# A change to a kernel

A Trainium2 kernel in Tile. Each change is traced through the code before it is run; then its result is given, and at the end why.

## The inputs

From the reference program:

~~~python
kernel_name = 'mk_decoder_postln_d1_seqx_r4_0f63d9'
~~~

The reference program's inputs, by name, type and shape:

~~~text
x: float32 [4, 512, 512]
ctx_1024: float32 [4, 512, 256]
L0_attn_Wq: float32 [512, 512]
L0_attn_Wk: float32 [512, 512]
L0_attn_Wv: float32 [512, 512]
L0_attn_Wo: float32 [512, 512]
L0_attn_rms_w: float32 [512]
L0_xattn_in_proj_w: float32 [512, 256]
L0_xattn_conv_w: float32 [512, 1, 4]
L0_xattn_conv_b: float32 [512]
L0_xattn_x_proj_w: float32 [48, 512]
L0_xattn_dt_proj_w: float32 [512, 16]
L0_xattn_dt_proj_b: float32 [512]
L0_xattn_A_log: float32 [512, 16]
L0_xattn_D: float32 [512]
L0_ffn_router_weight: float32 [64, 512]
L0_ffn_gate_up_proj: float32 [64, 512, 384]
L0_ffn_down_proj: float32 [64, 192, 512]
~~~

## The kernel

This version passes the check below. Parts that the changes do not touch are left out, as marked.

~~~python
from contextlib import ExitStack
import concourse.bass as bass
import concourse.tile as tile
from concourse import mybir
from concourse.bass import IndirectOffsetOnAxis
from concourse._compat import with_exitstack
F32 = mybir.dt.float32
F32R = mybir.dt.float32r
BF16 = mybir.dt.bfloat16
I32 = mybir.dt.int32
AF = mybir.ActivationFunctionType
ALU = mybir.AluOpType
PSUM = bass.MemoryType.PSUM
DRAM = bass.MemoryType.DRAM
B, T, E = 4, 512, 512
H, D = 16, 32
P = 128
NT = T // P
NK = E // P
DM = 256
NS = 16
NE = 64
CAP = 256
NTOK = B * T
FI = 192
ROWS = NTOK + CAP
XW = E + NE
# ... lines 28 to 38 stand in the diff
@with_exitstack
def kernel_body(ctx: ExitStack, tc: tile.TileContext, i: dict, out: bass.AP):
    nc = tc.nc
    def pool(name, bufs=1, space=None, stack=ctx):
        if space is None:
            return stack.enter_context(tc.tile_pool(name=name, bufs=bufs))
        return stack.enter_context(tc.tile_pool(name=name, bufs=bufs, space=space))
    dram = pool("dram", 1, DRAM)
    cp = pool("const")
    xext = dram.tile([ROWS, XW], F32, name="xext")
    ya = dram.tile([ROWS, E], F32, name="ya")
    slot_ids = dram.tile([NSLOT, 1], I32, name="slot_ids")
    ident = cp.tile([P, P], F32, name="ident")
    nc.sync.dma_start(ident, i["c_ident"])
    ph1 = ExitStack()
# ... lines 54 to 68 stand in the diff
def unordered(tc, writes, x):
    for w in writes[1:]:
        tc.declare_no_dep(x.ins, w.ins, reason="rows differ")
    after(tc, x, writes[0])
# ... lines 73 to 83 stand in the diff
    w1 = pool("w1", 1, stack=st)
    sb = pool("sb1", 1, stack=st)
    ps = pool("ps1", 1, PSUM, stack=st)
    dram = pool("dram1", 1, DRAM, stack=st)
    xdram = dram.tile([B, NS, T], F32, name="xdram")
    def mm(name):
        return ps.tile([P, 512], F32, tag="mm", name=name, bufs=2)
    def ma(name):
        return ps.tile([P, 512], F32, tag="ma", name=name, bufs=1)
    turnn = [0]
    def mp(name, first=False):
        turnn[0] += 1
        if first and turnn[0] % 3:
            return ps.tile([P, 512], F32, tag="st", name=name, bufs=2)
        return ps.tile([P, 512], F32, tag="mp", name=name, bufs=1)
    ctxs = {}
    def load_ctx(b):
        for h in range(2):
            c = sb.tile([P, NT, P], F32, tag="ctx", name="ctx", bufs=CTXB)
            nc.sync.dma_start(c, i["ctx_1024"][b, :, h * P : (h + 1) * P].rearrange("(t p) e -> p t e", p=P))
            ctxs[b, h] = c
    def mf(name):
        return ps.tile([P, 512], F32, tag="mf", name=name, bufs=1)
# ... lines 107 to 110 left out
    def wsplit(name, src):
        hi = w1.tile([P, NK, E], F32R, name=name + "h")
        lo = w1.tile([P, NK, E], F32R, name=name + "l")
        for k in range(0, NK, 2):
            raw = sb.tile([P, NK, SEG], F32, tag="db", name="raw", bufs=RING)
            raw = raw.rearrange("p k l -> p (k l)")[:, 0 : 2 * E].rearrange("p (k e) -> p k e", k=2)
            nc.sync.dma_start(raw, src[:, k : k + 2, :])
            nc.scalar.copy(hi[:, k : k + 2, :], raw)
            nc.gpsimd.tensor_tensor(lo[:, k : k + 2, :], raw, hi[:, k : k + 2, :].bitcast(F32), ALU.subtract)
        return hi, lo
    eps = w1.tile([P, 1], F32, name="eps")
    nc.vector.memset(eps, 1e-5)
    l1pb = w1.tile([P, 1], F32, name="l1pb")
    nc.vector.memset(l1pb, L1P[1])
    l1pt = w1.tile([P, 1], F32, name="l1pt")
    nc.vector.memset(l1pt, 200.0)
    ones1 = w1.tile([P, 1], F32, name="ones1")
    nc.vector.memset(ones1, 1.0)
    winT = w1.tile([P, 2, E], F32, name="winT")
    xpT = w1.tile([P, NK, 48], F32, name="xpT")
    rtT = w1.tile([P, NK, NE], F32, name="rtT")
    dtwS = w1.tile([80, E], F32R, name="dtwS")
    dtS = w1.tile([80, T], F32R, name="dtS")
    nc.gpsimd.memset(dtwS.bitcast(F32), 0.0)
    nc.gpsimd.memset(dtS.bitcast(F32), 0.0)
    def layernorm(dst, src, tmp, ssum, tag):
# ... lines 137 to 161 stand in the diff
        def proj(dst, w):
            n = 0
            for xj, wj in ((xh, w[0]), (xh, w[1]), (xl, w[0])):
# ... lines 165 to 174 stand in the diff
            pr = pq4[:, :, :, 0:8]
            m2 = sb.tile([P, H, 2, 8], F32, tag="m2", name="m2", bufs=1)
            cb = cosT[:, t : t + 1, :].rearrange("p o (j d) -> p o j d", j=2).to_broadcast([P, H, 2, 8])
# ... lines 178 to 188 stand in the diff
        qr, kr = rot
# ... lines 190 to 195 stand in the diff
        if t > 0:
            qTd = sb.tile([P, E], F32, tag="qTd", name="qTd", bufs=2)
            nc.vector.tensor_tensor(qTd, pt, qdec.rearrange("p g c -> p (g c)"), ALU.mult)
        yield
# ... lines 200 to 205 stand in the diff
            k3 = kr.rearrange("p (h d) -> p h d", h=H)
            nc.gpsimd.tensor_tensor(k3, k3, kdec.rearrange("p (h o) -> p h o", o=1).to_broadcast([P, H, 32]), ALU.mult)
        qkvs[b, t] = (qT, qTd, kT, kr, v)
        yield
    def attn_b(b, t):
# ... lines 211 to 239 stand in the diff
                kv = sb.tile([P, NK, P], F32, tag="kv", name="kv", bufs=1)
                nc.vector.tensor_tensor(kv, pk3, bdb, ALU.mult)
                kvs[b] = kv
            else:
                nkv = sb.tile([P, E], F32, tag="sm", name="nkv", bufs=2).rearrange("p (g c) -> p g c", g=NK)
# ... lines 245 to 268 stand in the diff
    def prep(b):
        ctxT = sb.tile([P, 2, T], F32, tag="ctxT", name="ctxT", bufs=1)
        if b > 0:
            load_ctx(b)
        for h in range(2):
            c = ctxs.pop((b, h))
# ... lines 275 to 310 stand in the diff
        yield
    halves = {}
    def prep_half(b, h):
        u = us[b]
        cols = slice(h * HL, (h + 1) * HL)
        dt = sb.tile([P, NK, HL], F32, tag="dt", name="dt", bufs=2)
        dtu = sb.tile([P, NK, HL], F32, tag="dtu", name="dtu", bufs=2)
        for k in range(0, NK, 2):
# ... lines 319 to 325 stand in the diff
        for t in (2 * h, 2 * h + 1):
# ... lines 327 to 335 stand in the diff
            if t % 2:
                halves[b, h] = (dt, dtu, acc)
            yield
    def softplus(dst, src, k):
        ax = sb.tile([P, 2, HL], F32, tag="ax", name="ax", bufs=1)
        e = sb.tile([P, 2, HL], F32, tag="e", name="e", bufs=1)
        pl = sb.tile([P, 2, HL], F32, tag="pl", name="pl", bufs=1)
        mk = sb.tile([P, 2, HL], mybir.dt.uint8, tag="mk", name="mk", bufs=1)
# ... lines 344 to 363 stand in the diff
    convw = wtile("convw", [P, NK, 4], i["L0_xattn_conv_w"].rearrange("(k p) o w -> p k (o w)", p=P), nc.scalar)
    convb = wtile("convb", [P, NK], i["L0_xattn_conv_b"].rearrange("(k p) -> p k", p=P))
    xpw = sb.tile([48, E], F32, tag="qT", name="xpw", bufs=2)
    nc.scalar.dma_start(xpw, i["L0_xattn_x_proj_w"])
    dtw = sb.tile([P, NK, 16], F32, tag="kT", name="dtw", bufs=2)
    nc.sync.dma_start(dtw, i["L0_xattn_dt_proj_w"].rearrange("(k p) n -> p k n", p=P))
    dtb = wtile("dtb", [P, NK], i["L0_xattn_dt_proj_b"].rearrange("(k p) -> p k", p=P), nc.scalar)
    aA = wtile("aA", [P, NK, NS], i["L0_xattn_A_log"].rearrange("(k p) n -> p k n", p=P))
    dD = wtile("dD", [P, NK], i["L0_xattn_D"].rearrange("(k p) -> p k", p=P), nc.scalar)
    for h in range(2):
        pt = mm("pt_win")
        for k in range(NK):
            nc.tensor.transpose(pt[:, k * P : (k + 1) * P], win[:, k, h * P : (h + 1) * P], ident)
        nc.scalar.copy(winT[:, h, :], pt)
    pt = mm("pt_xp")
    for k in range(NK):
        nc.tensor.transpose(pt[:, k * 48 : (k + 1) * 48], xpw[:, k * P : (k + 1) * P], ident[:48, :48])
    nc.scalar.copy(xpT.rearrange("p k n -> p (k n)"), pt[:, 0 : NK * 48])
    pt = mm("pt_dt")
    for k in range(NK):
        nc.tensor.transpose(pt[0:16, k * P : (k + 1) * P], dtw[:, k, :], ident)
    nc.scalar.copy(dtwS[0:16, :], pt[0:16, :])
    nc.vector.tensor_tensor(dtwS[64:80, :], pt[0:16, :], dtwS[0:16, :].bitcast(F32), ALU.subtract)
# ... lines 387 to 392 stand in the diff
    wk = wsplit("wk", i["L0_attn_Wk"].rearrange("(k p) n -> p k n", p=P))
    wv = wsplit("wv", i["L0_attn_Wv"].rearrange("(k p) n -> p k n", p=P))
    dmT = wtile("dmT", [P, H, P], i["c_dmT"])
    qdec = wtile("qdec", [P, NK, P], i["c_qdec"], nc.scalar)
    kdec = wtile("kdec", [P, H], i["c_kdec"], nc.scalar)
    rck = wtile("rck", [P, NK], i["c_rck"], nc.scalar)
    bdm = wtile("bdm", [P, P], i["c_bd"], nc.scalar)
    wo = wtile("wo", [P, NK, E], i["L0_attn_Wo"].rearrange("(k p) n -> p k n", p=P))
    rw = wtile("rw", [P, NK], i["L0_attn_rms_w"].rearrange("(k p) -> p k", p=P), nc.scalar)
    rt = sb.tile([NE, E], F32, tag="aT", name="rt", bufs=1)
    nc.scalar.dma_start(rt, i["L0_ffn_router_weight"])
    drain(prep(0))
    drain(prep_half(0, 0))
    for k in range(NK):
        nc.vector.tensor_scalar(wo[:, k, :], wo[:, k, :], rw[:, k : k + 1], None, ALU.mult)
    pt = mm("pt_rt")
    for k in range(NK):
        nc.tensor.transpose(pt[:, k * NE : (k + 1) * NE], rt[:, k * P : (k + 1) * P], ident[:NE, :NE])
    nc.scalar.copy(rtT.rearrange("p k n -> p (k n)"), pt[:, 0 : NK * NE])
    tri = w1.tile([P, P], BF16, name="tri")
    nc.gpsimd.dma_start(tri, i["c_tri"])
    onesb = w1.tile([P, P], BF16, name="onesb")
    nc.vector.memset(onesb, 1.0)
    ecol = wtile("ecol", [P, NE], i["c_ecol"])
    tokid = w1.tile([P, B * NT], I32, name="tokid")
    nc.gpsimd.iota(tokid, [[P, B * NT]], base=0, channel_multiplier=1)
    cnt = w1.tile([P, NE], BF16, name="cnt")
    nc.vector.memset(cnt, 0.0)
    ids0 = sb.tile([P, 2 * NE], I32, tag="sz", name="ids0", bufs=2)
    nc.gpsimd.iota(ids0, [[0, NE], [P, 2]], base=NTOK, channel_multiplier=1)
    slot_writes = [nc.sync.dma_start(slot_ids[:].rearrange("(p c) o -> p (c o)", p=P), ids0)]
    zero = sb.tile([P, E], F32, tag="sz", name="zero", bufs=2)
    nc.vector.memset(zero, 0.0)
    for r in range(CAP // P):
        rs = slice(NTOK + r * P, NTOK + (r + 1) * P)
        nc.sync.dma_start(xext[rs, 0:E], zero)
        nc.sync.dma_start(xext[rs, E:XW], zero[:, 0:NE])
        nc.sync.dma_start(ya[rs, :], zero)
    das = []
    for j in range(2):
        da = w1.tile([P, NK, SEG], F32, name=f"da{j}")
        nc.gpsimd.memset(da, 0.0)
# ... lines 435 to 477 stand in the diff
            x2, sz = acc[t - 2 * h], szs[t - 2 * h]
# ... lines 479 to 499 stand in the diff
            return sb.tile([P, NE], dt, tag="r_" + name, name="r_" + name, bufs=1)
        lg = s64("lg")
# ... lines 502 to 524 stand in the diff
        hi = lg
        nc.vector.tensor_scalar(hi, pos, 128.0, 1.0 - 128.0 * 128.0, ALU.is_ge, ALU.mult)
        ok = s64("ok")
        nc.vector.scalar_tensor_tensor(ok, pos, float(CAP), sel, ALU.is_lt, ALU.mult)
        nc.vector.scalar_tensor_tensor(hi, pos, 128.0, hi, ALU.mult, ALU.add)
        nc.vector.tensor_tensor(hi, ecol, hi, ALU.subtract)
        nc.vector.tensor_tensor(hi, hi, ok, ALU.mult)
        v8 = sb.tile([P, 8], F32, tag="v8", name="v8", bufs=1)
        nc.vector.max(v8, hi)
        rows = sb.tile([P, 8], I32, tag="rows", name="rows", bufs=3)
# ... lines 535 to 559 stand in the diff
            if b > 0:
                yield from prep(b)
                yield from prep_half(b, 0)
            yield from prep_half(b, 1)
    at = attn_all()
# ... lines 565 to 590 stand in the diff
    ps = pool("ps2", 1, PSUM, stack=st)
    ids = sb.tile([P, 2 * NE], I32, name="ids")
    ld = nc.sync.dma_start(ids, slot_ids[:].rearrange("(p c) o -> p (c o)", p=P))
    for w in slot_writes:
        after(tc, ld, w)
    gup = i["L0_ffn_gate_up_proj"]
    dwn = i["L0_ffn_down_proj"]
    NC2 = CAP // P
    raw, wts, rows, xts, pss, hs, outs, adds = {}, {}, {}, {}, {}, {}, {}, {}
    def load(e):
        wg = sb.tile([P, NK, 2 * FI], F32, tag="wg", name="wg", bufs=3)
        nc.sync.dma_start(wg, gup[e].rearrange("(k p) f -> p k f", p=P))
        wd = sb.tile([P, 2, E], F32, tag="wd", name="wd", bufs=3)
        nc.sync.dma_start(wd[:, 0, :], dwn[e, 0:P, :])
        nc.sync.dma_start(wd[0:64, 1, :], dwn[e, P:FI, :])
        raw[e] = (wg, wd)
    def gather(e, c):
        x = sb.tile([P, XW], F32, tag="xg", name="xg", bufs=8)
        nc.gpsimd.indirect_dma_start(
            out=x[:], out_offset=None, in_=xext[:],
            in_offset=IndirectOffsetOnAxis(ap=ids[:, 2 * e + c : 2 * e + c + 1], axis=0))
        rows[e, c] = x
    def wsplit(e, part):
# ... lines 614 to 622 left out
        if part in (0, 1):
            ks = slice(2 * part, 2 * part + 2)
            src = wgv[:, ks, :, 0:P]
            nc.scalar.copy(gh[:, ks, 0:2, :], src)
            nc.vector.tensor_tensor(gl[:, ks, 0:2, :], src, gh[:, ks, 0:2, :].bitcast(F32), ALU.subtract)
        elif part == 2:
            src = wgv[:, :, :, P:FI]
            h_ = gh[:, :, 2, :].rearrange("p k (j f) -> p k j f", j=2)
            nc.scalar.copy(h_, src)
            nc.vector.tensor_tensor(gl[:, :, 2, :].rearrange("p k (j f) -> p k j f", j=2), src, h_.bitcast(F32), ALU.subtract)
        elif part == 3:
            nc.scalar.copy(dh[:, 0, :], wd[:, 0, :])
            nc.vector.tensor_tensor(dl[:, 0, :], wd[:, 0, :], dh[:, 0, :].bitcast(F32), ALU.subtract)
        else:
            nc.scalar.copy(dh[0:64, 1, :], wd[0:64, 1, :])
            nc.vector.tensor_copy(dh[64:128, 1, :], wd[0:64, 1, :])
            nc.vector.tensor_tensor(dl[0:64, 1, :], wd[0:64, 1, :], dh[0:64, 1, :].bitcast(F32), ALU.subtract)
    def turn(e):
        pt = []
        for k in range(NK):
            if k % 2 == 0:
                pt.append(ps.tile([P, 2, CAP], F32, tag="pt", name="pt", bufs=2))
            for c in range(NC2):
                nc.tensor.transpose(pt[-1][:, k % 2, c * P : (c + 1) * P], rows[e, c][:, k * P : (k + 1) * P], ident)
        xts[e] = pt
    def xsplit(e):
        pt = xts[e]
        xh = sb.tile([P, NK, CAP], F32R, tag="xh", name="xh", bufs=2)
        xl = sb.tile([P, NK, CAP], F32R, tag="xl", name="xl", bufs=2)
        for k in range(0, NK, 2):
            nc.scalar.copy(xh[:, k : k + 2, :], pt[k // 2])
            nc.vector.tensor_tensor(xl[:, k : k + 2, :], pt[k // 2], xh[:, k : k + 2, :].bitcast(F32), ALU.subtract)
        xts[e] = (xh, xl)
    def up(e, j):
        gh, gl = wts[e][0:2]
        xh, xl = xts[e]
        if j == 0:
            pg = ps.tile([P, 2, CAP], F32, tag="pg", name="pg", bufs=2)
            pm = ps.tile([P, 512], F32, tag="pm", name="pm", bufs=2)
            pss[e] = (pg, pm)
        pg, pm = pss[e]
        dst = (pg[:, 0, :], pg[:, 1, :], pm[:, 0:CAP])[j]
        n = 0
        for wj, xj in ((gh, xh), (gl, xh), (gh, xl)):
            for k in range(NK):
                nc.tensor.matmul(dst, wj[:, k, j, :], xj[:, k, :], start=(n == 0), stop=(n == 3 * NK - 1))
                n += 1
    def act0(e):
        pg, pm = pss[e]
# ... lines 672 to 674 left out
        nc.vector.tensor_tensor(h0, pg[:, 1, :], s0, ALU.mult)
        hs[e] = [h0]
    def act1(e):
        pg, pm = pss[e]
# ... lines 679 to 681 left out
        nc.vector.tensor_tensor(h1[0:64, :], pm[64:128, 0:CAP], s1[64:128, :], ALU.mult)
        hs[e].append(h1)
    def hsplit0(e):
        h0 = hs[e][0]
        h0h = sb.tile([P, CAP], F32R, tag="h0h", name="h0h", bufs=2)
        h0l = sb.tile([P, CAP], F32R, tag="h0l", name="h0l", bufs=2)
        nc.scalar.copy(h0h, h0)
        nc.vector.tensor_tensor(h0l, h0, h0h.bitcast(F32), ALU.subtract)
        hs[e] = [h0h, h0l]
    def hsplit1(e):
        h1 = hs[e].pop()
        h1s = sb.tile([P, CAP], F32R, tag="h1s", name="h1s", bufs=2)
        nc.scalar.copy(h1s[0:64, :], h1[0:64, :])
        nc.vector.tensor_tensor(h1s[64:128, :], h1[0:64, :], h1s[0:64, :].bitcast(F32), ALU.subtract)
        hs[e].append(h1s)
    def down(e, c):
        dh, dl = wts[e][2:4]
        h0h, h0l, h1s = hs[e]
        cs = slice(c * P, (c + 1) * P)
        po = ps.tile([P, E], F32, tag="po", name="po", bufs=2)
# ... lines 702 to 707 left out
    def scatter(e, c):
        yo = sb.tile([P, E], F32, tag="yo", name="yo", bufs=6)
        nc.scalar.activation(yo, outs.pop((e, c)), AF.Copy, scale=rows.pop((e, c))[:, E + e : E + e + 1])
        w = nc.gpsimd.indirect_dma_start(
            out=ya[:], out_offset=IndirectOffsetOnAxis(ap=ids[:, 2 * e + c : 2 * e + c + 1], axis=0),
            in_=yo[:], in_offset=None, compute_op=ALU.add, bounds_check=ROWS - 1, oob_is_err=True)
        adds[e, c] = w
        if e > 0:
            if c == 1:
                tc.declare_no_dep(w.ins, adds[e, 0].ins, reason="rows differ")
            for cc in range(NC2):
                after(tc, w, adds[e - 1, cc])
    steps = ((load, 4), (gather, 3, 0), (gather, 3, 1), (up, 0, 0), (wsplit, 1, 0), (up, 0, 1), (act0, 0), (wsplit, 1, 1),
             (turn, 1), (hsplit0, 0), (xsplit, 1), (up, 0, 2), (wsplit, 1, 2), (act1, 0), (down, -1, 0), (wsplit, 1, 3), (hsplit1, 0),
             (scatter, -1, 0), (down, -1, 1), (wsplit, 1, 4), (scatter, -1, 1))
    with tc.manual_schedule():
        for j in range(-4, NE + 1):
            for f, d, *args in steps:
                if 0 <= j + d < NE:
                    f(j + d, *args)
    eps = sb.tile([P, 1], F32, name="eps2")
    nc.vector.memset(eps, 1e-5)
    tc.keep_in_program_order(nc.scalar.preload_act_table_set("natural_log_exp_and_others"))
    G = 4
    yv = ya[0:NTOK, :].rearrange("(g c p) d -> g p c d", p=P, c=G)
    ov = out.rearrange("b t d -> (b t) d").rearrange("(g c p) d -> g p c d", p=P, c=G)
    fin = []
    for g in range(NTOK // (G * P)):
        a = sb.tile([P, G, E], F32, tag="fa", name="fa", bufs=4)
        ld = (nc.sync, nc.scalar)[g % 2].dma_start(a, yv[g])
        for c in range(NC2):
            after(tc, ld, adds[NE - 1, c])
        fin.append(a)
    for g, a in enumerate(fin):
        mv = sb.tile([P, G, 2], F32, tag="mv", name="mv", bufs=2)
        for c in range(G):
            st6 = sb.tile([P, 6], F32, tag="st6", name="st6", bufs=4)
# ... lines 745 to 751 stand in the diff
        for c in range(G):
            if c % 2:
                nc.vector.tensor_scalar(o[:, c, :], a[:, c, :], mv[:, c, 0:1], r[:, c : c + 1], ALU.subtract, ALU.mult)
            else:
                nc.scalar.activation(o[:, c, :], a[:, c, :], AF.Identity, bias=nb[:, c : c + 1], scale=r[:, c : c + 1])
        (nc.sync, nc.scalar)[g % 2].dma_start(ov[g], o)
_INS = ["x", "ctx_1024", "L0_attn_Wq", "L0_attn_Wk", "L0_attn_Wv", "L0_attn_Wo", "L0_attn_rms_w",
        "L0_xattn_in_proj_w", "L0_xattn_conv_w", "L0_xattn_conv_b", "L0_xattn_x_proj_w", "L0_xattn_dt_proj_w",
        "L0_xattn_dt_proj_b", "L0_xattn_A_log", "L0_xattn_D", "L0_ffn_router_weight", "L0_ffn_gate_up_proj",
        "L0_ffn_down_proj"]
_OUTS = [((4, 512, 512), "float32")]
def _consts():
    import numpy as np
    f = np.float32
    freq = (f(1.0 / 1024.0) ** np.linspace(0.0, 1.0, 8, dtype=f)).astype(f)
    theta = np.arange(T, dtype=f)[:, None] * freq[None, :]
    cos = np.cos(theta.astype(f)).astype(f)
    sin = np.sin(theta.astype(f)).astype(f)
    ct = np.concatenate([cos, cos], 1).reshape(NT, P, 16).transpose(1, 0, 2)
    sn = np.concatenate([-sin, sin], 1).reshape(NT, P, 16).transpose(1, 0, 2)
    start = 2.0 ** (-2.0 ** (-(4 - 3)))
    slopes = np.array([start * start**k for k in range(H)], dtype=f)
    r = np.exp(-slopes).astype(f).astype(np.float64)
    c = np.arange(P)
# ... lines 776 to 778 left out
    dmT = np.where(diff[None] >= 0, r[:, None, None] ** np.maximum(diff, 0)[None], 0.0).astype(f)
    bd = (c[:, None] // 32 == c[None, :] // 32).astype(f)
    rC = (r ** 128.0).astype(f)
    rck = np.stack([np.repeat(rC[4 * g : 4 * g + 4], 32) for g in range(NK)], 1).astype(f)
    q4 = np.stack([np.repeat(qdec[4 * g : 4 * g + 4], 32, axis=0) for g in range(NK)], 1)
    return {
        "c_ident": np.eye(P, dtype=f),
        "c_cos": ct, "c_sin": sn,
        "c_qdec": q4, "c_kdec": kdec.T, "c_rck": rck, "c_bd": bd,
        "c_dmT": dmT.reshape(NK, 4, P, P).transpose(1, 0, 2, 3).reshape(H, P, P).transpose(1, 0, 2),
        "c_tri": (c[:, None] < c[None, :]).astype(f),
        "c_ecol": np.broadcast_to((BIG - 2.0 * np.arange(NE)).astype(f)[None, :], (P, NE)),
    }
def _build(nc, inputs):
    import numpy as np
    arrays, aps = {}, {}
    consts = _consts()
    for name in _INS + list(consts):
        a = np.ascontiguousarray(consts[name] if name in consts else inputs[name])
        arrays[f"in_{name}_dram"] = a
        aps[name] = nc.dram_tensor(f"in_{name}_dram", a.shape, mybir.dt.from_np(a.dtype), kind="ExternalInput").ap()
    outs = [nc.dram_tensor(f"out_{j}_dram", s, mybir.dt.from_np(np.dtype(d)), kind="ExternalOutput").ap()
# ... lines 801 to 804 left out
def kernel(**inputs):
    import concourse.bacc as bacc
    from concourse.bass_utils import run_bass_kernel_spmd
# ... lines 808 to 811 left out
~~~

## The check

Each version is built for the chip and then run in the instruction-level simulator with its race detector on. The run must end, and the outputs must be finite and agree with the reference within bounds. A version can fail by a data race, a semaphore race, a deadlock, NaN or inf, wrong values, a read of memory that it has not written, or a refusal by the build. The simulator fills memory that was never written with NaN and refuses most reads of bytes that still belong to an earlier tile. Tile gives a tile its slot at its first write; tiles of one tag take their slots in the order in which the code first writes them, while other ready work may be reordered; a deadlock over slots is found when the kernel is built.

## Change 1, to the kernel above

~~~diff
--- before.py
+++ after.py
@@ -28,11 +28,13 @@
 NSLOT = NE * CAP
 BIG = 32768.0
 L1P = (0.5709343914455971, -0.437830540460525, 0.8083043568124023)
-LEAD = 6
-YA = (24,) + (12,) * 7
-YP = (7, 7)
-RATE_F = 0.4
-F0 = 0
+LEAD = 36
+YA = (46,) + (36,) * 7
+YP = (25, 25)
+HOPA, HOPB = 18, 15
+SLOTS = 2 * B * NS
+RATE_F = (2.6, 3.4)
+FS = (2, 5)
 RING = 3
 CTXB = 1
 SCAT = 1
@@ -54,15 +56,20 @@
     slot_writes = mixer_body(tc, nc, i, pool, ph1, cp, ident, xext, ya, slot_ids)
     ph1.close()
     ffn_body(tc, nc, i, pool, ctx, cp, ident, xext, ya, slot_ids, out, slot_writes)
-def rsqrt_into(nc, pl, dst, var, eps, tag, n=1.0):
+def rsqrt_steps(nc, pl, dst, var, eps, tag, n=1.0):
     w = dst.shape[-1]
     v = pl.tile([P, 2, w], F32, tag=tag + "v", name=tag + "v", bufs=2)
     y, q = v[:, 0, :], v[:, 1, :]
     nc.scalar.activation(y, var, AF.Ln, bias=eps, scale=1.0 / n)
     nc.scalar.activation(y, y, AF.Exp, scale=-0.5)
+    yield
     nc.vector.scalar_tensor_tensor(q, var, n * 1e-5, y, ALU.add, ALU.mult)
     nc.vector.scalar_tensor_tensor(q, q, -0.5 / n, y, ALU.mult, ALU.mult)
     nc.vector.scalar_tensor_tensor(dst, q, 1.5, y, ALU.add, ALU.mult)
+def drain(g, n=10**9):
+    for _ in range(n):
+        if next(g, "end") == "end":
+            return
 def after(tc, a, b, sync=True):
     kind = mybir.DependencyClass.Sync if sync else mybir.DependencyClass.NoSync
     tc.add_manual_dep(a.ins, b.ins.name, mybir.DependencyInfo(kind, mybir.DependencyReason.DATA), reason="order")
@@ -73,11 +80,8 @@
     writes.append(x)
 def silu(tc, nc, *args):
     xs = [nc.scalar.activation(dst, src, AF.Silu) for dst, src in args]
-    with tc.high_priority():
-        y = nc.scalar.preload_act_table_set("natural_log_exp_and_others")
-    for x in xs:
-        after(tc, y, x, sync=False)
-    return y
+    y = nc.scalar.preload_act_table_set("natural_log_exp_and_others")
+    return xs, y
 HL = T // 2
 SEG = HL + 1
 def mixer_body(tc, nc, i, pool, st, cp, ident, xext, ya, slot_ids):
@@ -137,25 +141,27 @@
         ssq = sb.tile([P, 1], F32, tag=tag + "q", name="ssq", bufs=2)
         nc.scalar.activation(tmp, src, AF.Square, bias=ssum, scale=-float(E), accum_out=ssq)
         rs = sb.tile([P, 2], F32, tag=tag + "r", name="lnr", bufs=2)
-        rsqrt_into(nc, sb, rs[:, 0:1], ssq, eps, tag, float(E) ** 3)
+        yield from rsqrt_steps(nc, sb, rs[:, 0:1], ssq, eps, tag, float(E) ** 3)
         nc.vector.tensor_scalar(rs[:, 1:2], ssum, -1.0 / E, rs[:, 0:1], ALU.mult, ALU.mult)
+        yield
         nc.scalar.activation(dst, src, AF.Identity, bias=rs[:, 1:2], scale=rs[:, 0:1])
     def load_x(b, t):
         xt = sb.tile([P, E], F32, tag="xt", name="xt", bufs=2)
         nc.sync.dma_start(xt, i["x"][b, t * P : (t + 1) * P, :])
         xts[b, t] = xt
     x1s = {}
+    nextx = {}
     kvs = {}
     qkvs = {}
     def attn_a(b, t):
-        if (b, t) not in xts:
-            load_x(b, t)
         xt = xts[b, t]
         pt = ma("pt_x")
         for k in range(NK):
             nc.tensor.transpose(pt[:, k * P : (k + 1) * P], xt[:, k * P : (k + 1) * P], ident)
+        yield
         xh = sb.tile([P, E], F32R, tag="xh", name="xh", bufs=1)
         nc.scalar.copy(xh, pt)
+        yield
         xl = sb.tile([P, E], F32R, tag="xl", name="xl", bufs=1)
         nc.vector.tensor_tensor(xl, pt, xh.bitcast(F32), ALU.subtract)
         yield
@@ -165,10 +171,13 @@
                 for k in range(NK):
                     nc.tensor.matmul(dst, xj[:, k * P : (k + 1) * P], wj[:, k, :], start=(n == 0), stop=(n == 3 * NK - 1))
                     n += 1
+                    if n == 6:
+                        yield
+            yield
         rot = []
         for name, w in (("q", wq), ("k", wk)):
             pq = ma("p" + name)
-            proj(pq, w)
+            yield from proj(pq, w)
             r = sb.tile([P, H, 2, 16], F32, tag=name + "r", name=name + "r", bufs=1 + (name == "k"))
             pq4 = pq.rearrange("p (h j d) -> p h j d", h=H, j=2)
             nc.scalar.copy(r[:, :, :, 8:16], pq4[:, :, :, 8:16])
@@ -178,11 +187,11 @@
             sn = sinT[:, t : t + 1, :].rearrange("p o (j d) -> p o j d", j=2).to_broadcast([P, H, 2, 8])
             nc.vector.tensor_tensor(r[:, :, :, 0:8], pr, cb, ALU.mult)
             nc.vector.tensor_tensor(m2, pr, sn, ALU.mult)
+            yield
             nc.gpsimd.tensor_tensor(r[:, :, :, 0:8], r[:, :, :, 0:8], m2[:, :, ::-1, :], ALU.add)
             rot.append(r.rearrange("p h j d -> p (h j d)"))
-            yield
         pv = ma("pv")
-        proj(pv, wv)
+        yield from proj(pv, wv)
         v = sb.tile([P, E], F32, tag="v", name="v", bufs=2)
         nc.scalar.copy(v, pv)
         yield
@@ -190,6 +199,7 @@
         pt = ma("pt_q")
         for k in range(NK):
             nc.tensor.transpose(pt[:, k * P : (k + 1) * P], qr[:, k * P : (k + 1) * P], ident)
+        yield
         qT = sb.tile([P, E], F32, tag="qT", name="qT", bufs=2)
         nc.scalar.copy(qT, pt)
         qTd = None
@@ -200,6 +210,7 @@
         pt = ma("pt_k")
         for k in range(NK):
             nc.tensor.transpose(pt[:, k * P : (k + 1) * P], kr[:, k * P : (k + 1) * P], ident)
+        yield
         kT = sb.tile([P, E], F32, tag="kT", name="kT", bufs=2)
         nc.scalar.copy(kT, pt)
         if t < NT - 1:
@@ -211,29 +222,49 @@
         kv = kvs.get(b)
         qT, qTd, kT, kd, v = qkvs.pop((b, t))
         pa = ps.tile([P, 512], F32, tag="pa", name="pa", bufs=1)
-        if t > 0:
-            for g in range(NK):
-                gs = slice(g * P, (g + 1) * P)
-                nc.tensor.matmul(pa[:, gs], kv[:, g, :], qTd[:, gs], start=(g == 0), stop=False, skip_group_check=True)
-        for hh in range(4):
+        def scores(hh):
             hs = slice(hh * 32, hh * 32 + 32)
             sc = mm("sc")
             for g in range(NK):
                 gs = slice(g * P, (g + 1) * P)
                 nc.tensor.matmul(sc[:, gs], kT[hs, gs], qT[hs, gs], start=True, stop=True, tile_position=(hh * 32, 0))
+            return sc
+        def decay(hh, sc):
             sm = sb.tile([P, 512], F32, tag="sm", name="sm", bufs=2)
             nc.vector.tensor_tensor(sm, sc, dmT[:, 4 * hh : 4 * hh + 4, :].rearrange("p h c -> p (h c)"), ALU.mult)
+            return sm
+        def intra(hh, sm):
+            hs = slice(hh * 32, hh * 32 + 32)
             for g in range(NK):
                 gs = slice(g * P, (g + 1) * P)
                 h = 4 * g + hh
                 nc.tensor.matmul(pa[hs, gs], v[:, h * 32 : h * 32 + 32], sm[:, gs],
                                  start=(t == 0 and g == 0), stop=True, skip_group_check=True, tile_position=(0, hh * 32))
-            yield
+        scs, sms = {}, {}
+        for hh in range(6):
+            if hh == 0 and t > 0:
+                for g in range(NK):
+                    gs = slice(g * P, (g + 1) * P)
+                    nc.tensor.matmul(pa[:, gs], kv[:, g, :], qTd[:, gs], start=(g == 0), stop=False, skip_group_check=True)
+            if hh >= 2:
+                intra(hh - 2, sms.pop(hh - 2))
+            if 1 <= hh <= 4:
+                sms[hh - 1] = decay(hh - 1, scs.pop(hh - 1))
+            if hh < 4:
+                scs[hh] = scores(hh)
+            if hh < 5:
+                yield
         if t < NT - 1:
             pk = mm("pk")
             for g in range(NK):
                 gs = slice(g * P, (g + 1) * P)
                 nc.tensor.matmul(pk[:, gs], kd[:, gs], v[:, gs], start=True, stop=True)
+        yield
+        sq = sb.tile([P, E], F32, tag="sm", name="sq", bufs=2)
+        nc.scalar.activation(sq, pa, AF.Square)
+        aT = sb.tile([P, E], F32, tag="aT", name="aT", bufs=1)
+        nc.scalar.copy(aT, pa)
+        if t < NT - 1:
             bdb = bdm.rearrange("p (o c) -> p o c", o=1).to_broadcast([P, NK, P])
             pk3 = pk.rearrange("p (g c) -> p g c", g=NK)
             if t == 0:
@@ -245,24 +276,29 @@
                 nc.vector.tensor_tensor(nkv, pk3, bdb, ALU.mult)
                 nc.gpsimd.tensor_tensor(kv, kv, rck.rearrange("p (g o) -> p g o", o=1).to_broadcast([P, NK, P]), ALU.mult)
                 nc.gpsimd.tensor_tensor(kv, kv, nkv, ALU.add)
-        sq = sb.tile([P, E], F32, tag="sm", name="sq", bufs=2)
-        nc.scalar.activation(sq, pa, AF.Square)
-        aT = sb.tile([P, E], F32, tag="aT", name="aT", bufs=1)
-        nc.scalar.copy(aT, pa)
+        yield
         pss = mm("pss")
         for g in range(NK):
             nc.tensor.matmul(pss[:, 0:1], sq[:, g * P : (g + 1) * P], ones1, start=(g == 0), stop=(g == NK - 1))
+        yield
         rstd = sb.tile([P, 1], F32, tag="rstd", name="rstd", bufs=2)
-        rsqrt_into(nc, sb, rstd, pss[:, 0:1], eps, "rs", float(E))
-        yield
+        rg = rsqrt_steps(nc, sb, rstd, pss[:, 0:1], eps, "rs", float(E))
+        drain(rg, 1)
         po = mm("po")
         for k in range(NK):
             nc.tensor.matmul(po, aT[:, k * P : (k + 1) * P], wo[:, k, :], start=(k == 0), stop=(k == NK - 1))
+            if k == 1:
+                yield
+        drain(rg)
+        yield
         xr = xts.pop((b, t))
+        if (b, t) in nextx:
+            load_x(*nextx[b, t])
         xsum = sb.tile([P, 1], F32, tag="xsum", name="xsum", bufs=2)
         nc.vector.scalar_tensor_tensor(xr, po, rstd, xr, ALU.mult, ALU.add, accum_out=xsum)
+        yield
         x1 = sb.tile([P, E], F32, tag="x1", name="x1", bufs=6)
-        layernorm(x1, xr, x1, xsum, "a")
+        yield from layernorm(x1, xr, x1, xsum, "a")
         x1s[b, t] = x1
         yield
     us, cTs = {}, {}
@@ -275,36 +311,45 @@
             pt = mp("pt_c", b == 0)
             for t in range(NT):
                 nc.tensor.transpose(pt[:, t * P : (t + 1) * P], c[:, t, :], ident)
+            yield
             nc.scalar.copy(ctxT[:, h, :], pt)
-        yield
+            yield
         u = sb.tile([P, NK, T], F32, tag="u", name="u", bufs=1)
         for k in range(NK):
             px = mp("px", b == 0)
             for h in range(2):
                 nc.tensor.matmul(px, winT[:, h, k * P : (k + 1) * P], ctxT[:, h, :], start=(h == 0), stop=(h == 1))
+            yield
             cv = u[:, k, :]
             nc.scalar.activation(cv, px, AF.Identity, bias=convb[:, k : k + 1], scale=convw[:, k, 3:4])
+            yield
             for s in range(1, 4):
                 nc.vector.scalar_tensor_tensor(cv[:, s:], px[:, : T - s], convw[:, k, 3 - s : 4 - s], cv[:, s:], ALU.mult, ALU.add)
             yield
         if b == 0:
-            y = silu(tc, nc, *((u[:, k, :], u[:, k, :]) for k in range(NK)))
+            xs, y = silu(tc, nc, *((u[:, k, :], u[:, k, :]) for k in range(NK)))
+            for x in xs:
+                after(tc, y, x, sync=False)
             after(tc, nc.scalar.activation(aA, aA, AF.Exp), y, sync=False)
             nc.vector.tensor_scalar(aA, aA, -1.0, None, ALU.mult)
         else:
             silu(tc, nc, (u.rearrange("p k l -> p (k l)"), u.rearrange("p k l -> p (k l)")))
+        yield
         pxd = mp("pxd", b == 0)
         for k in range(NK):
             nc.tensor.matmul(pxd[0:48, :], xpT[:, k, :], u[:, k, :], start=(k == 0), stop=(k == NK - 1))
+        yield
         xd = sb.tile([P, NT, P], F32, tag="ctx", name="xd", bufs=CTXB)[0:48].rearrange("p t e -> p (t e)")
         nc.scalar.copy(xd, pxd[0:48, :])
         nc.scalar.copy(dtS[0:16, :], xd[0:16, :])
         nc.scalar.copy(dtS[64:80, :], xd[0:16, :])
         nc.vector.tensor_tensor(dtS[32:48, :], xd[0:16, :], dtS[0:16, :].bitcast(F32), ALU.subtract)
         nc.sync.dma_start(xdram[b], xd[16:32, :])
+        yield
         pct = mp("pct", b == 0)
         for t in range(NT):
             nc.tensor.transpose(pct[:, t * 16 : (t + 1) * 16], xd[32:48, t * P : (t + 1) * P], ident[32:48, 32:48])
+        yield
         cT = sb.tile([P, NT, NS], F32, tag="cT", name="cT", bufs=2)
         nc.scalar.copy(cT.rearrange("p t n -> p (t n)"), pct[:, 0 : NT * NS])
         us[b], cTs[b] = u, cT
@@ -319,7 +364,8 @@
             pd = mp("pd", (b, h) == (0, 0))
             for kk in (k, k + 1):
                 nc.tensor.matmul(pd[:, (kk - k) * HL : (kk - k + 1) * HL], dtwS[:, kk * P : (kk + 1) * P], dtS[:, cols], start=True, stop=True)
-            softplus(dt[:, k : k + 2, :], pd.rearrange("p (k l) -> p k l", k=2), k)
+            yield
+            yield from softplus(dt[:, k : k + 2, :], pd.rearrange("p (k l) -> p k l", k=2), k)
             nc.vector.tensor_tensor(dtu[:, k : k + 2, :], dt[:, k : k + 2, :], u[:, k : k + 2, cols], ALU.mult)
             yield
         acc = []
@@ -327,9 +373,11 @@
             ud = sb.tile([P, 2, HL], F32, tag="e", name="ud", bufs=1).rearrange("p k l -> p (k l)").rearrange("p (k l) -> p k l", k=NK)
             for k in range(NK):
                 nc.scalar.mul(ud[:, k, :], u[:, k, t * P : (t + 1) * P], dD[:, k : k + 1])
+            yield
             pu = mp("pu")
             for k in range(NK):
                 nc.tensor.transpose(pu[:, k * P : (k + 1) * P], ud[:, k, :], ident)
+            yield
             a = sb.tile([P, E], F32, tag="acc", name="acc", bufs=5)
             nc.scalar.copy(a, pu)
             acc.append(a)
@@ -344,20 +392,15 @@
         for j in range(2):
             nc.scalar.activation(dst[:, j, :], src[:, j, :], AF.Relu, bias=dtb[:, k + j : k + j + 1])
             nc.scalar.activation(ax[:, j, :], src[:, j, :], AF.Abs, bias=dtb[:, k + j : k + j + 1])
+        yield
         nc.scalar.activation(e, ax, AF.Exp, scale=-1.0)
         nc.scalar.activation(ax, e, AF.Ln, bias=1.0)
         nc.scalar.activation(pl, e, AF.Square, scale=L1P[0], bias=l1pb)
         nc.scalar.activation(mk, e, AF.Relu, scale=-1e4, bias=l1pt)
+        yield
         nc.vector.scalar_tensor_tensor(pl, pl, L1P[2], e, ALU.add, ALU.mult)
         nc.vector.copy_predicated(ax, mk, pl)
         nc.vector.tensor_tensor(dst, ax, dst, ALU.add)
-    def drain(g, n=10**9):
-        for _ in range(n):
-            if next(g, "end") == "end":
-                return
-    def chain(*gs):
-        for g in gs:
-            yield from g
     load_ctx(0)
     win = sb.tile([P, NK, DM], F32, tag="u", name="win", bufs=1)
     nc.scalar.dma_start(win, i["L0_xattn_in_proj_w"].rearrange("(k p) n -> p k n", p=P))
@@ -387,6 +430,7 @@
     nc.scalar.copy(dtwS[32:48, :], pt[0:16, :])
     xts = {}
     load_x(0, 0)
+    load_x(0, 1)
     wq = wsplit("wq", i["L0_attn_Wq"].rearrange("(k p) n -> p k n", p=P))
     cosT = wtile("cosT", [P, NT, 16], i["c_cos"], nc.scalar)
     sinT = wtile("sinT", [P, NT, 16], i["c_sin"], nc.scalar)
@@ -435,43 +479,66 @@
         das.append(da)
     carry = w1.tile([P, NS, NK], F32, name="carry")
     bbs = {}
-    def scan_step(b, h, n):
-        dt, dtu, acc = halves[b, h]
-        cT = cTs[b]
-        if n % 2 == 0:
+    dbs = {}
+    def scan_bb(m):
+        s, n = divmod(m, NS)
+        b, h = divmod(s, 2)
+        if n % 2 == 0 and m < SLOTS:
             bb = sb.tile([P, 2, HL], F32, tag="bb", name="bb", bufs=2)
             nc.sync.dma_start(bb, xdram[b, n : n + 2, h * HL : (h + 1) * HL].rearrange("(o n) l -> o n l", o=1).to_broadcast([P, 2, HL]))
-            bbs[0] = bb
-        da = das[n % 2]
-        for k in range(NK):
-            nc.scalar.activation(da[:, k, 1:SEG], dt[:, k, :], AF.Exp, scale=aA[:, k, n : n + 1])
+            bbs[m // 2] = bb
+    def scan_mul(m):
+        s, n = divmod(m, NS)
+        b, h = divmod(s, 2)
+        dt, dtu, _ = halves[b, h]
         db = sb.tile([P, NK, SEG], F32, tag="db", name="db", bufs=RING)
+        dbs[m] = db
         if h == 0:
             nc.gpsimd.memset(db[:, :, 0], 0.0)
         else:
-            nc.scalar.copy(db[:, :, 0], carry[:, n, :])
-        mul = nc.gpsimd.tensor_tensor(db[:, :, 1:SEG], dtu, bbs[0][:, n % 2 : n % 2 + 1, :].to_broadcast([P, NK, HL]), ALU.mult)
-        s = db
-        nc.vector.tensor_tensor_scan(s.rearrange("p k l -> p (k l)"), da.rearrange("p k l -> p (k l)"),
-                                     db.rearrange("p k l -> p (k l)"), 0.0, ALU.mult, ALU.add)
-        if h == 0:
-            nc.scalar.copy(carry[:, n, :], s[:, :, HL])
-        for j in range(2):
-            pst = ps.tile([P, 512], F32, tag="st", name="pst", bufs=2)
-            for k in range(NK):
-                nc.tensor.transpose(pst[:, k * P : (k + 1) * P], s[:, k, 1 + j * P : 1 + (j + 1) * P], ident)
-            nc.vector.scalar_tensor_tensor(acc[j], pst, cT[:, 2 * h + j, n : n + 1], acc[j], ALU.mult, ALU.add)
-        return mul
+            nc.gpsimd.tensor_copy(db[:, :, 0], carry[:, n, :])
+        nc.gpsimd.tensor_tensor(db[:, :, 1:SEG], dtu, bbs[m // 2][:, n % 2 : n % 2 + 1, :].to_broadcast([P, NK, HL]), ALU.mult)
+    def scan_exp(m, ks):
+        s, n = divmod(m, NS)
+        dt = halves[divmod(s, 2)][0]
+        for k in ks:
+            nc.scalar.activation(das[n % 2][:, k, 1:SEG], dt[:, k, :], AF.Exp, scale=aA[:, k, n : n + 1])
+    def scan_run(m):
+        n, h = m % NS, m // NS % 2
+        db = dbs[m]
+        flat = db.rearrange("p k l -> p (k l)")
+        nc.vector.tensor_tensor_scan(flat, das[n % 2].rearrange("p k l -> p (k l)"), flat, 0.0, ALU.mult, ALU.add)
+    psts = {}
+    def scan_turn(m, j):
+        s = dbs[m]
+        if j == 0 and m // NS % 2 == 0:
+            nc.gpsimd.tensor_copy(carry[:, m % NS, :], s[:, :, HL])
+        pst = ps.tile([P, 512], F32, tag="st", name="pst", bufs=2)
+        for k in range(NK):
+            nc.tensor.transpose(pst[:, k * P : (k + 1) * P], s[:, k, 1 + j * P : 1 + (j + 1) * P], ident)
+        psts[m, j] = pst
+        if j == 1:
+            del dbs[m]
+    def scan_sum(m, j):
+        s, n = divmod(m, NS)
+        b, h = divmod(s, 2)
+        acc = halves[b, h][2]
+        nc.vector.scalar_tensor_tensor(acc[j], psts.pop((m, j)), cTs[b][:, 2 * h + j, n : n + 1], acc[j], ALU.mult, ALU.add)
     def finish(b, h):
         acc = halves[b, h][2]
         szs, pzs = [], []
         for t in (2 * h, 2 * h + 1):
-            pz = mp("pz") if t % 2 else mf("pz")
+            pz = mf("pz")
             for k in range(NK):
                 nc.tensor.transpose(pz[:, k * P : (k + 1) * P], x1s[b, k][:, t * P : (t + 1) * P], ident)
             sz = sb.tile([P, E], F32, tag="sz", name="sz", bufs=2)
             szs.append(sz)
+            yield
+            if t % 2 == 0:
+                nc.scalar.copy(sz, pz)
+                pz = sz
             pzs.append(pz)
+            yield
         silu(tc, nc, *zip(szs, pzs))
         yield
         for t in (2 * h, 2 * h + 1):
@@ -479,21 +546,25 @@
             nc.vector.tensor_tensor(x2, x2, sz, ALU.mult)
             xsum = sb.tile([P, 1], F32, tag="xsum2", name="xsum2", bufs=2)
             nc.vector.scalar_tensor_tensor(x2, x2, 1.0, x1s[b, t], ALU.mult, ALU.add, accum_out=xsum)
-            layernorm(x2, x2, sz, xsum, "b")
-            yield
+            yield
+            yield from layernorm(x2, x2, sz, xsum, "b")
+            yield
+            r0 = b * T + t * P
+            nc.sync.dma_start(xext[r0 : r0 + P, 0:E], x2)
+            nc.sync.dma_start(ya[r0 : r0 + P, :], x2)
             pt = mf("pt_2")
             for k in range(NK):
                 nc.tensor.transpose(pt[:, k * P : (k + 1) * P], x2[:, k * P : (k + 1) * P], ident)
+            yield
             nc.scalar.copy(sz, pt)
+            yield
             plg = mf("plg")
             for k in range(NK):
                 nc.tensor.matmul(plg[:, 0:NE], sz[:, k * P : (k + 1) * P], rtT[:, k, :], start=(k == 0), stop=(k == NK - 1))
+            yield
             wt = sb.tile([P, NE], F32, tag="wt", name="wt", bufs=2)
-            route(b, t, plg, wt)
-            r0 = b * T + t * P
-            nc.sync.dma_start(xext[r0 : r0 + P, 0:E], x2)
+            yield from route(b, t, plg, wt)
             nc.sync.dma_start(xext[r0 : r0 + P, E:XW], wt)
-            nc.sync.dma_start(ya[r0 : r0 + P, :], x2)
             yield
     def route(b, t, plg, wt):
         def s64(name, dt=F32):
@@ -502,23 +573,26 @@
         nc.vector.tensor_copy(lg, plg[:, 0:NE])
         m8 = sb.tile([P, 8], F32, tag="m8", name="m8", bufs=1)
         nc.vector.max(m8, lg)
+        nm = sb.tile([P, 1], F32, tag="nm", name="nm", bufs=1)
+        nc.vector.tensor_scalar(nm, m8[:, 0:1], -1.0, None, ALU.mult)
         rp = s64("rp")
         nc.vector.match_replace(rp, m8, lg, -3.0e38)
         sel = s64("sel", BF16)
         nc.vector.tensor_tensor(sel, lg, rp, ALU.not_equal)
-        nm = sb.tile([P, 1], F32, tag="nm", name="nm", bufs=1)
-        nc.vector.tensor_scalar(nm, m8[:, 0:1], -1.0, None, ALU.mult)
+        yield
         ex = s64("ex")
         se = sb.tile([P, 2], F32, tag="se", name="se", bufs=1)
         nc.scalar.activation(ex, lg, AF.Exp, bias=nm, accum_out=se[:, 0:1])
+        pp = plg[:, NE : 2 * NE]
+        nc.tensor.matmul(pp, tri, sel, start=True, stop=False)
+        nc.tensor.matmul(pp, onesb, cnt, start=False, stop=True)
+        yield
         rs = sb.tile([P, 2], F32, tag="rsm", name="rsm", bufs=1)
         nc.vector.reciprocal(rs[:, 0:1], se[:, 0:1])
         nc.vector.scalar_tensor_tensor(ex, ex, rs[:, 0:1], sel, ALU.mult, ALU.mult, accum_out=se[:, 1:2])
         nc.vector.reciprocal(rs[:, 1:2], se[:, 1:2])
         nc.vector.tensor_scalar(wt, ex, rs[:, 1:2], None, ALU.mult)
-        pp = plg[:, NE : 2 * NE]
-        nc.tensor.matmul(pp, tri, sel, start=True, stop=False)
-        nc.tensor.matmul(pp, onesb, cnt, start=False, stop=True)
+        yield
         nc.vector.tensor_tensor(cnt, cnt, sel, ALU.add)
         pos = rp
         nc.vector.tensor_copy(pos, pp)
@@ -535,25 +609,28 @@
         nc.vector.tensor_scalar(rows, v8, -1.0, BIG, ALU.mult, ALU.add)
         scats.extend((rows, b * NT + t, k) for k in range(8))
     scats = []
-    def scatter(n, behind=None):
+    def scatter(n):
         for rows, j, k in scats[:n]:
             w = nc.gpsimd.indirect_dma_start(
                 out=slot_ids[:], out_offset=IndirectOffsetOnAxis(ap=rows[:, k : k + 1], axis=0),
                 in_=tokid[:, j : j + 1], in_offset=None, bounds_check=NSLOT - 1, oob_is_err=False)
             unordered(tc, slot_writes, w)
-            if behind is not None:
-                after(tc, w, behind, sync=False)
         del scats[:n]
+    tiles = [(b, t) for b in range(B) for t in range(NT)]
+    nextx.update(zip(tiles, tiles[2:]))
     def attn_all():
-        tiles = [(b, t) for b in range(B) for t in range(NT)]
         yield from attn_a(*tiles[0])
         for j, bt in enumerate(tiles):
             gb = attn_b(*bt)
             ga = attn_a(*tiles[j + 1]) if j + 1 < len(tiles) else iter(())
-            for _ in range(6):
-                drain(gb, 1)
+            nb = 0
+            for n in range(HOPA):
                 drain(ga, 1)
+                while nb < (n + 1) * HOPB / HOPA:
+                    drain(gb, 1)
+                    nb += 1
                 yield
+            drain(ga)
             drain(gb)
     def prep_all():
         for b in range(B):
@@ -565,26 +642,57 @@
     pr = prep_all()
     fin = iter(())
     drain(at, LEAD)
-    for s in range(2 * B):
-        b, h = divmod(s, 2)
-        if s > 0:
-            fin = finish(*divmod(s - 1, 2))
-        na, nf, np = 0, 0, 0
-        for n in range(NS):
-            scatter(SCAT, scan_step(b, h, n))
-            while na < YA[s] * (n + 1) / NS:
-                drain(at, 1)
-                na += 1
-            while nf < RATE_F * (n + 1 - F0):
-                drain(fin, 1)
-                nf += 1
-            while np < YP[h] * (n + 1) / NS:
-                drain(pr, 1)
-                np += 1
+    cn = [0, 0]
+    with tc.manual_schedule():
+        scan_bb(0)
+        scan_mul(0)
+        scan_exp(0, range(NK))
+        for m in range(SLOTS + 1):
+            s, n = divmod(m, NS)
+            h = s % 2
+            nf = 0
+            if n == FS[h] and 0 < s:
+                drain(fin)
+                fin = finish(*divmod(s - 1, 2))
+                nfin = 0
+            def others(frac):
+                if m == SLOTS:
+                    return
+                x = (n + frac) / NS
+                while cn[0] < sum(YA[:s]) + YA[s] * x:
+                    drain(at, 1)
+                    cn[0] += 1
+                while cn[1] < sum(YP[i % 2] for i in range(s)) + YP[h] * x:
+                    drain(pr, 1)
+                    cn[1] += 1
+            if m % 2 == 0:
+                scan_bb(m + 2)
+            if m < SLOTS:
+                scan_run(m)
+            if m > 0:
+                scan_turn(m - 1, 0)
+                scan_turn(m - 1, 1)
+            if m + 1 < SLOTS:
+                scan_mul(m + 1)
+                scatter(SCAT)
+                scan_exp(m + 1, (0, 1))
+            others(0.33)
+            if m > 0:
+                scan_sum(m - 1, 0)
+            others(0.5)
+            if m > 0:
+                scan_sum(m - 1, 1)
+            if s > 0 and n >= FS[h]:
+                while nfin < RATE_F[h] * (n - FS[h] + 1):
+                    drain(fin, 1)
+                    nfin += 1
+            if m + 1 < SLOTS:
+                scan_exp(m + 1, (2, 3))
+            others(1.0)
+        drain(at)
         drain(fin)
-    drain(at)
-    drain(finish(B - 1, 1))
-    scatter(len(scats))
+        drain(finish(B - 1, 1))
+        scatter(len(scats))
     return slot_writes
 def ffn_body(tc, nc, i, pool, st, cp, ident, xext, ya, slot_ids, out, slot_writes):
     sb = pool("sb2", 1, stack=st)
@@ -745,7 +853,7 @@
             nc.vector.bn_stats(st6, a[:, c, :])
             nc.vector.bn_aggr(mv[:, c, :], st6)
         r = sb.tile([P, G], F32, tag="lnr", name="lnr", bufs=2)
-        rsqrt_into(nc, sb, r, mv[:, :, 1], eps, "ln")
+        drain(rsqrt_steps(nc, sb, r, mv[:, :, 1], eps, "ln"))
         nb = sb.tile([P, G], F32, tag="lnb", name="lnb", bufs=2)
         nc.vector.scalar_tensor_tensor(nb, mv[:, :, 0], -1.0, r, ALU.mult, ALU.mult)
         o = sb.tile([P, G, E], F32, tag="fo", name="fo", bufs=2)
~~~

### Trace

1. Hunks in order.
   - Constants: LEAD=36, YA=(46,36×7), YP=(25,25), HOPA=18, HOPB=15, SLOTS=128, RATE_F, FS.
   - `rsqrt_into` becomes `rsqrt_steps` and yields once, and `drain` becomes top level.
   - `silu` loses its priority block and its order edges.
   - `layernorm`, `attn_a`, `attn_b`, `prep`, `prep_half`, `softplus`, `finish` and `route` get more yields. `attn_b` pipelines scores/decay/intra (tags "mm", "sm", "pa") and moves the x load to `load_x(*nextx[b, t])` (tag "xt", 2 slots).
   - `scan_step` splits into bb/mul/exp/run/turn/sum ("bb" 2, "db" 3, "st" 2), and the carry copies move to GpSimd.
   - `finish` uses "mf" for both pz and copies one to sz. `route` reorders its matmuls.
   - The main loop runs under `tc.manual_schedule()`.
   - The final layernorm drains the rsqrt.

2. What does the manual order allow? In the passing FFN, `(load, 4)` writes the "wg" tile of expert j+4 into the slot of j+1 (3 buffers), and `(wsplit, 1, 0)` reads that older tile later in program order. So a first write may stand before the old tile's last reader, provided they sit on different engines. The write then waits at the head of its queue. The danger is a cycle through an engine's order.

3. Scan rings. At slot m, `scan_bb(m + 2)` takes the slot of pair m/2−1, last read by `scan_mul(m-1)` in slot m−2: closed. "db": `scan_mul(m+1)` reuses the tile of m−2, whose last transposes are in slot m−1: closed by three buffers. "st": two psts per slot, both summed in the same slot before the next pair: closed. `das[n % 2]`: `scan_exp(m+1)` overwrites the array read by `scan_run(m-1)`, which is earlier.

4. Operands. `nc.gpsimd.tensor_copy(db[:, :, 0], carry[:, n, :])` is SBUF to SBUF, legal for GpSimd. `carry` is written in `scan_turn(m, 0)` for h=0, 16 slots before its h=1 read. In `finish`, `pz = sz` makes silu in place on sz, and the other pz is a PSUM read by ScalarE: legal.

5. Yield counts. `attn_a`: 3, then q 3, k 3, v 3, then 4, which is 16. `attn_b`: five for hh, then pk, kv, pss, po k==1, rg, stt, two in layernorm, last: 14. `load_x` lies in drain 11, the layernorm Square in 12, its DVE part in 13, `nc.scalar.activation(dst, src, AF.Identity...)` in 14. `prep`: 4+12+5=21. `prep_half`: 8+6=14.

6. Does `halves` exist when `scan_mul(m+1)` needs it? The pr totals are 14, 49, 63, 98, 112, 147, 161. At s=1, the end of n=14 gives 25+23.44, so 49 calls: exactly enough for slot 31. At s=3 99≥98, and at s=5 149≥147. Closed.

7. Do x1 and acc slots free in time? The x1 tile of (1,2) is written near s=2, n=8–9; the slot's old tile x1s[0,0] is last read by the pz transposes of finish(0,1), done by n=3. acc index 15 reuses index 10, whose last readers are in finish call 10, at n=5 of s=6, one slot before the acc copy at n=6. Closed.

8. Does x1s exist for finish(0,0)? At s=1, n=5 the at generator has had 36+58=94 calls; x1 of tile 3 appears at call 32+54=86. Closed.

9. "xt": tile j+2 takes the slot of tile j, which is `xr`. `load_x(*nextx[b, t])` stands before the stt on xr and before layernorm's `src` reads. So the sync DMA waits until the Identity of drain 14 has read xr. In hops, drain 11 falls in hop 12 (13·15/18=10.83), drain 14 in hop 15 (13.33). Hop n of tile j is call 17+18j+n: load at 29+18j, Identity at 32+18j. For s≥1 the call count is 46+36s+36x, so a load is relative call 1 or 19 of each half, and its Identity relative call 4 or 22.

10. Which sync DMAs queue behind the load before that Identity? Load at n=0 frac 0.33 or n=8 frac 0.33; Identity at n=1 or n=9, frac 0.5. `scan_bb` runs at even slot starts, so none lies between. The finish stores fall outside as well: for h=0, call 16 is at n=7 and call 21 at n=9 after frac 0.5; for h=1, calls 10, 16 and 21 are at n=7, n=9 after 0.5, and n=11.

11. What about `load_ctx(b)`, also on `nc.sync`? It is the first call of prep(b): pr calls 15, 64, 113.
    - b=1: 25x>14 gives s=0, n=8 frac 1.0. The s=0 load of tile j=2 (call 65) comes at n=9 frac 1.0, later. No conflict.
    - b=3: 100+25x>112 gives s=4, n=7 frac 1.0, ahead of the load at n=8. No conflict.
    - b=2: s=2, n=8, frac 0.33, x=0.520625. cn[0] bound: 82+18.74=100.74, so cn[0] moves 100→101, call 137=29+18·6. That is `load_x` for tile 8, waiting on xr of tile 6. Then, in the same `others`, the cn[1] bound 50+13.016=63.016 moves 63→64: prep(2) begins and its context DMA goes on sync behind the load.

12. Following that case through ScalarE order. Call 64 also queues `nc.tensor.transpose(pt[:, t * P : (t + 1) * P], c[:, t, :], ident)`, needing the context tile.
    - n=8 frac 0.5: at call 138 only (drain 12, Square).
    - n=8 frac 1.0, x=0.5625: the at bound 102.25 gives call 139 (drain 13). The pr bound 64.06 gives call 65, `nc.scalar.copy(ctxT[:, h, :], pt)`.
    - n=9 frac 0.33: bound 102.99, no at call.
    - n=9 frac 0.5: bound 103.375 gives call 140, drain 14: the Identity that reads xr.

    So ScalarE meets the ctxT copy before the Identity. The Trainium skill's PSUM page states that ScalarE's queue is strict FIFO.

13. Does anything break the loop? The ctxT copy waits for the transposes, these for the context DMA, this stands on sync behind `load_x`, that waits for xr's slot, and xr is held until the Identity behind the ctxT copy. If the manual block keeps program order per engine, sync included, the later context DMA does not pass the waiting one. The other "xt" slot holds tile 7, whose own attn_b comes later, so it is not free. "ctx" itself is free: its xd was last read by pct in prep(1). No line releases xr earlier. The finding is a closed cycle over a slot.

14. Is this dependent on timing? No: the order is fixed by the counts in s=2, provided the manual block keeps program order per engine, sync included. If it kept one global order, a load placed before the last reads of its slot's tile would stall even sooner, but the FFN argues against that reading.

15. The remaining places (scan rings, accumulators, x1, route operands) show no value or race fault. The certain fault on the printed counts is the xt/ctx cycle in slot m=40, found over slots at the build. The forecast is a deadlock; the residual doubt is how strictly the manual block orders the sync queue.

Verdict before the run: it deadlocks (chance of passing: 14 in 100).

### Result

The version deadlocked.

~~~text
DeadlockException: Deadlock detected!
Tile xt_3001 (needed by I-3002, InstDMACopy from kernel.py::150) is waiting for a slot of tag 'xt' (without tag= or offset=, a tile's tag is its name) of pool 'sb1' (bufs=2); all of that tag's slots are held by xt_1976, xt_2491.
Tile db_3107 (needed by I-3108, InstMemset from kernel.py::497) is waiting for a slot of tag 'db' (without tag= or offset=, a tile's tag is its name) of pool 'sb1' (bufs=3); all of that tag's slots are held by db_2919, db_2988, db_3065.
If the tiles on a line above must be live at the same time, raise bufs= for their tag or give some of them another tag.
  line 917, in kernel: arrays = _build(nc, inputs)
  line 910, in _build: with tile.TileContext(nc) as tc:
~~~

## Trying a fix

Steps 11 to 13 found it: xt_3001 fits tile 8's load in slot 40, with xt_1976 and xt_2491 as tiles 6 and 7. The stalled TensorE queue then leaves db_2919 untransposed, so db_3107 waits. The load must follow the Identity's read of xr.

~~~diff
--- before.py
+++ after.py
@@ -293,6 +293,4 @@
         yield
         xr = xts.pop((b, t))
-        if (b, t) in nextx:
-            load_x(*nextx[b, t])
         xsum = sb.tile([P, 1], F32, tag="xsum", name="xsum", bufs=2)
         nc.vector.scalar_tensor_tensor(xr, po, rstd, xr, ALU.mult, ALU.add, accum_out=xsum)
@@ -301,4 +299,6 @@
         yield from layernorm(x1, xr, x1, xsum, "a")
         x1s[b, t] = x1
+        if (b, t) in nextx:
+            load_x(*nextx[b, t])
         yield
     us, cTs = {}, {}
~~~

The load now follows every read of xr in program order, so the context DMA of prep(2) no longer stands behind it. Tile j+2 is still loaded before its attn_a begins in the next round, with the same two slots and no extra space. The recounted dt, acc and x1 rings stay closed. The last rows tile waits for scatters placed after it, but these sit on another queue and do not need it. A hidden second fault is the remaining risk. Chance of passing: 84 in 100.

The patched version passed the check.

The run confirms that the cycle is gone once `load_x` follows the `Identity`, on two "xt" slots. The patch cures the fault for the check; the patched version was not run on a chip. It gives up three attention calls of lead for the prefetch and keeps the rest of the change. A third "xt" slot alone is no mend here: its 2,048 bytes a partition do not fit beside the pools as they stand.

## Why change 1 failed

The rule: a slot is freed only by the last accesses to its tile, here reads, while each queue in the manual block keeps its order. It rests on the message, the code's counts and, for ScalarE's FIFO, the Trainium skill's PSUM page. Before the change `attn_a` loaded tile j+1 into the slot of tile j-1, whose `attn_b` was already drained in program order, and there was no manual block.

On a chip. The build stops while the instructions are being ordered, so no program exists and nothing reaches a chip.

The trace in hindsight. Steps 11 to 13 decided it: the load at call 137, `prep(2)` at prep call 64 in the same slot, and the `Identity` at call 140 recount correctly. Step 10 has one false figure: for h=1 "n=7, n=9 after 0.5, and n=11" should end in n=10, since 3.4 × 6 = 20.4 already admits call 21; the conclusion there stands. Steps 9 and 10 place the loads for s≥1 only. In s=0 a `scan_bb` does lie between a load and its `Identity`: `scan_bb(6)` after the load at call 47, and `scan_bb(12)` after the load at call 65. Both are harmless, since `scan_mul(6)` and `scan_mul(12)`, their first readers, come in slots 5 and 11, after the `Identity` of slots 4 and 10. Step 4's "16 slots" counts scan indices: `scan_turn(m, 0)` runs in slot m+1 and `scan_mul(m + 16)` in slot m+15, so the carry is written 14 slots before its read, and the conclusion stands. Step 3 closed the "db" ring rightly on its own terms; the message's db line follows from the stalled TensorE. The result bears on the doubt in steps 14 and 15: GpSimd went on to db_3107 after xt_3001 was stuck, so the block did not keep one global order. That the sync queue kept its own order is inferred from the deadlock, and the patched version, which moves only the load, passed, as that reading expects.

To carry over. When a prefetch is moved ahead of the last readers of the tile whose slot it takes, in a manually ordered block, list what follows it on the same DMA queue before those readers. If another engine needs that later transfer before it can reach them, the slot never frees.
